# A change to a kernel

A Trainium2 kernel in raw Bass. Each change is traced through the code before it is run; then its result is given, and at the end why.

## The inputs

From the reference program:

~~~python
kernel_name = 'mk_adj_resnorm_d4_adj_r2_ac0af1'
~~~

The reference program's inputs, by name, type and shape:

~~~text
x: float32 [16, 512, 256]
adj: float32 [512, 512]
L0_gnn_weight: float32 [256, 256]
L0_gnn_bias: float32 [256]
L1_gnn_w_qkv: float32 [256, 768]
L1_gnn_w_proj: float32 [256, 256]
L1_gnn_b_proj: float32 [256]
L1_gnn_ln_gamma: float32 [256]
L1_gnn_ln_beta: float32 [256]
L2_gnn_w3_w: float32 [256, 512]
L2_gnn_w3_b: float32 [256]
L2_gnn_u3_w: float32 [256, 256]
L2_gnn_u3_b: float32 [256]
L2_gnn_w4_w: float32 [256, 512]
L2_gnn_w4_b: float32 [256]
L2_gnn_w5_w: float32 [256, 512]
L2_gnn_w5_b: float32 [256]
L2_gnn_u5_w: float32 [256, 256]
L2_gnn_u5_b: float32 [256]
L3_gnn_Wq: float32 [256, 256]
L3_gnn_bq: float32 [256]
L3_gnn_Wk: float32 [256, 256]
L3_gnn_bk: float32 [256]
L3_gnn_Wv: float32 [256, 256]
L3_gnn_bv: float32 [256]
L3_gnn_Wo: float32 [256, 256]
L3_gnn_bo: float32 [256]
~~~

## The kernel

This version passes the check below. Parts that the changes do not touch are left out, as marked.

~~~python
from contextlib import ExitStack
import concourse.bass as bass
from concourse import mybir
F32 = mybir.dt.float32
F32R = mybir.dt.float32r
BF16 = mybir.dt.bfloat16
ALU = mybir.AluOpType
ACT = mybir.ActivationFunctionType
AX_X = mybir.AxisListType.X
P = 128
BANKS = 8
STREAMS = 2
LN_EPS = 1e-5
MASKED = 3e38
FAR = 1e9
GRU_STEPS = 3
LEAD = 3
P_RING = 4
SPARE = 32
HI, LO = 0, 1
class Signal:
    def __init__(self, sem, steps):
        self.sem, self.steps, self.next = sem, list(steps), 0
    def at(self, step, it):
        return it * len(self.steps) + self.steps.index(step) + 1
    def raised_by(self, instruction, step):
        assert self.steps[self.next] == step, (self.sem, self.steps[self.next], step)
        self.next = (self.next + 1) % len(self.steps)
        instruction.then_inc(self.sem, 1)
def attention_step(layer, t, tiles, per_group):
    step = [("attend", layer, "scores", t + LEAD)] if t + LEAD < tiles else []
    step.append(("attend", layer, "transpose", t))
    if t % per_group == 2 and t >= per_group:
        step.append(("attend", layer, "values", t // per_group - 1))
    if t == tiles - 1:
        step.append(("attend", layer, "values", t // per_group))
    return step
def weave(steps, chain):
    out, n = [], 0
    for unit, follow in chain:
        if unit:
            out.append(unit)
        for step in steps[n:n + follow]:
            out += step
        n += follow
    for step in steps[n:]:
        out += step
    return out
def adj_resnorm_kernel(nc, x, adj, w0, b0, wqkv, wproj, bproj, gamma, beta, w3, w3b, u3, u3b, w4, w4b,
                       w5, w5b, u5, u5b, wq, bq, wk, bk, wv, bv, wo, bo, out):
    B, N, D = x.shape
    H = 8
    HD = D // H
    NT = N // P
    FT = D // P
    HG = P // HD
    G = H // HG
    HALVES = 2
    QH = N // HALVES
    QT = QH // P
    PASSES = B // STREAMS
    SCALE = float(HD) ** -0.5
    GROUP = HG * QT
    GROUPS = G * HALVES
    TILES = GROUPS * GROUP
    ALL = STREAMS * TILES
    js = range(STREAMS)
    def head(j):
        return [(("scale", j), 0), (("ax", j), 1), (("w0", j), 3), (("norm0", j), 2), (("x1T", j), 2),
                (("qkv", 1, j), 0)]
    def gated(j):
        chain = [(("proj1", j), 2), (("norm_o", j), 2), (("norm1", j), 2), (("x2T", j), 1)]
        for s in range(GRU_STEPS):
            chain += [(("adj_h", s, j), 0), (("gates", s, j), 1), (("update", s, j), 1), (("blend", s, 0, j), 1),
                      (("blend", s, 1, j), 1), (("hT", s, j), 1)]
        return chain + [(None, 1), (("norm2", j), 2), (("x3T", j), 1), (("qkv", 3, j), 0)]
    steps = {n: [attention_step(n, t, ALL, GROUP) for t in range(ALL)] for n in (1, 3)}
    ahead = {n: [("attend", n, "scores", t) for t in range(LEAD)] for n in (1, 3)}
    SCHEDULE = [unit for unit, _ in head(0)] + ahead[1]
    SCHEDULE += weave(steps[1][:TILES], head(1))
    SCHEDULE += weave(steps[1][TILES:], [(None, 3)] + gated(0))
    SCHEDULE += ahead[3]
    SCHEDULE += weave(steps[3][:TILES], gated(1))
    SCHEDULE += weave(steps[3][TILES:], [(None, 3), (("proj3", 0), 3), (("norm3", 0), 0)])
    SCHEDULE += [("proj3", 1), ("norm3", 1)]
    on_bank = [[] for _ in range(BANKS)]
    bank_of, is_open, at = {}, set(), 0
    def take(*name):
        nonlocal at
        while at in is_open:
            at = (at + 1) % BANKS
        on_bank[at].append(name)
        bank_of[name] = at
        at = (at + 1) % BANKS
    for unit in SCHEDULE:
        kind, j = unit[0], unit[-1]
        if kind in ("ax", "x1T", "x2T", "x3T", "w0", "proj1", "proj3"):
# ... lines 98 to 103 left out
        elif kind in ("adj_h", "hT"):
# ... lines 105 to 112 left out
    col, at = {}, 0
# ... lines 114 to 116 left out
    WC = at
    PLAIN = col["w3"]
    x_v = x.rearrange("b (t p) d -> b p t d", p=P)
    out_v = out.rearrange("b (t p) d -> b p t d", p=P)
    with ExitStack() as ctx:
        def sb(name, shape, dt=F32):
            return ctx.enter_context(nc.sbuf_tensor(name, shape, dt))
        def sem(name):
            return ctx.enter_context(nc.semaphore(name))
        bank = [ctx.enter_context(nc.psum_tensor(f"bank{i}", [P, 512], F32)) for i in range(BANKS)]
        W = sb("W", [P, 2, FT, WC], F32R)
        adjT = sb("adjT", [P, 2, NT, N], F32R)
        mask1 = sb("mask1", [P, NT, N], BF16)
        mask3 = sb("mask3", [P, NT, N])
        rows = sb("rows", [P, 6, D])
        cols = sb("cols", [P, 7, FT])
        ident = sb("ident", [P, P])
        dinv = sb("dinv", [P, 3, NT])
        power = sb("power", [P, NT])
        eps = sb("eps", [P, NT])
        ones = sb("ones", [P, QT * HG])
        spare = sb("spare", [P, SPARE])
        res = [sb(f"res{j}", [P, NT, D]) for j in js]
        vh = [sb(f"vh{j}", [P, NT * D]) for j in js]
        feat = [sb(f"feat{j}", [P, 2, FT, N], F32R) for j in js]
        qn = [sb(f"qn{j}", [P, 2, 2 * N], F32R) for j in js]
        ka = [sb(f"ka{j}", [P, 2, FT, N], F32R) for j in js]
        stats = [sb(f"stats{j}", [P, NT, 6]) for j in js]
        mv = [sb(f"mv{j}", [P, NT, 2]) for j in js]
        rstd = [sb(f"rstd{j}", [P, NT]) for j in js]
        gate_z32 = sb("gate_z32", [P, FT, N])
        gate_t32 = sb("gate_t32", [P, FT, N])
        PT = sb("PT", [P, 2 * HG * NT * QH])
        probs = sb("probs", [P, P_RING, N])
        least = sb("least", [P, P_RING])
        sums = sb("sums", [P, 2, QT * HG])
        recip = sb("recip", [P, 2, QT * HG])
        rsum = sb("rsum", [P, QT, HG * HD])
        o32 = sb("o32", [P, 2, QH])
        pt_v = PT[:, :].rearrange("p (b h k q) -> p b h k q", b=2, h=HG, k=NT)
        v_v = [vh[j][:, :].rearrange("p (t d) -> p t d", t=NT) for j in js]
        h_v = [vh[j][:, :].rearrange("p (f n) -> p f n", f=FT) for j in js]
        nat = [qn[j][:, :, :].rearrange("p s (t d) -> p s t d", t=NT) for j in js]
        q_v = [qn[j][:, :, :].rearrange("p s (g n) -> p s g n", g=G) for j in js]
        tz, tr, hv = [gate_z32] * STREAMS, [gate_t32] * STREAMS, [gate_t32] * STREAMS
        raw = PT[:, 0:FT * PLAIN].rearrange("p (k c) -> p k c", k=FT)
        raw_w = [PT[:, FT * PLAIN + i * FT * 2 * D:FT * PLAIN + (i + 1) * FT * 2 * D]
                 .rearrange("p (o c) -> p o c", o=FT) for i in range(3)]
        raw_u = [res[1][:, 0:FT, :], res[1][:, FT:2 * FT, :]]
        adj_n = probs
        def wide(r, n):
            return rows[:, r:r + 1, :].broadcast_to([P, n, D])
        full = [sem(f"bank{i}_full") for i in range(BANKS)]
        x_loaded = [sem(f"x_loaded{j}") for j in js]
        stored = [sem(f"stored{j}") for j in js]
# ... lines 172 to 193 left out
        def signals(name, steps):
            return [Signal(sem(f"{name}{j}"), steps) for j in js]
# ... lines 196 to 201 left out
        qk_lo = signals("qk_lo", qk_steps[1] + a_steps + qk_steps[3])
# ... lines 203 to 219 left out
        exped = Signal(sem("exped"), tiles_all)
        pt_act = Signal(sem("pt_act"), [f"{n}.{t}" for n in (1, 3) for t in range(0, STREAMS * TILES, 2)])
        pt_dve = Signal(sem("pt_dve"), [f"{n}.{t}" for n in (1, 3) for t in range(1, STREAMS * TILES, 2)])
        recip_ready = Signal(sem("recip_ready"), groups_all)
        rsum_ready = Signal(sem("rsum_ready"), groups_all)
        rb_ready = Signal(sem("rb_ready"), groups_all)
        o32_ready = Signal(sem("o32_ready"), groups_all)
# ... lines 227 to 249 left out
        def place(*name):
            return bank[bank_of[name]]
        def wait_free(pe, it, *name):
            uses = on_bank[bank_of[name]]
            n = uses.index(name)
            if n:
                sig, step = last_read(*uses[n - 1])
                pe.wait_ge(sig.sem, sig.at(step, it))
        def fill(instruction, *name):
            instruction.then_inc(full[bank_of[name]], 1)
        def wait_full(eng, it, *name):
            uses = on_bank[bank_of[name]]
            eng.wait_ge(full[bank_of[name]], it * len(uses) + uses.index(name) + 1)
        def tile_of(t):
            j, r = divmod(t, TILES)
            gh, r = divmod(r, GROUP)
            h, q = divmod(r, QT)
            return j, gh // HALVES, gh % HALVES, h, q
        block = ctx.enter_context(nc.Block())
        RAW_LOADS = 16 * (1 + 3 + 2 + 7 + 6 + 7)
        PREP_SPLIT = 18
        PREP_DVE = PREP_SPLIT + NT + 5
        DVE_MARKS = STREAMS * (5 * NT + NT + NT // 2 + GRU_STEPS * 2 * FT)
        @block.sync
        def _(sp):
            def raw_load(dst, src, **how):
                sp.dma_start(dst, src, **how).then_inc(raw_loaded, 16)
            raw_load(adj_n[:, :, :], adj.rearrange("(t p) m -> p t m", p=P))
            for i, w in enumerate((w3, w4, w5)):
                raw_load(raw_w[i], w.rearrange("(o p) c -> p o c", p=P))
            for i, w in enumerate((u3, u5)):
                raw_load(raw_u[i], w.rearrange("(o p) c -> p o c", p=P))
            for name, w in (("w0", w0), ("q1", wqkv), ("o1", wproj), ("q3", wq), ("k3", wk), ("v3", wv), ("o3", wo)):
                c = col[name]
                raw_load(raw[:, :, c:c + w.shape[1]], w.rearrange("(k p) c -> p k c", p=P))
            for i, b in enumerate((b0, bproj, gamma, beta, bv, bo)):
                raw_load(rows[:, i, :], b.partition_broadcast(P))
            for i, b in enumerate((bq, bk, w3b, u3b, w4b, w5b, u5b)):
                raw_load(cols[:, i, :], b.rearrange("(f p) -> p f", p=P),
                         allow_slow_non_contiguous=True)
            sp.wait_ge(prep_dve, PREP_DVE)
            def load(j, it):
                sp.dma_start(res[j][:, :, :], x_v[it * STREAMS + j]).then_inc(x_loaded[j], 16)
            def store(j, it):
                sp.wait_ge(norm_ready[j].sem, norm_ready[j].at(f"n3{NT - 1}", it))
                sp.dma_start(out_v[it * STREAMS + j], res[j][:, :, :]).then_inc(stored[j], 16)
            for j in js:
                load(j, 0)
            with sp.Fori(1, PASSES) as it:
                for j in js:
                    store(j, it - 1)
                    sp.wait_ge(stored[j], it * 16)
                    load(j, it)
            for j in js:
                store(j, PASSES - 1)
            for j in js:
                sp.wait_ge(stored[j], PASSES * 16)
        @block.gpsimd
        def _(pool):
            pool.memset(ident[:, :], 0.0).then_inc(prep_pool, 1)
            pool.memset(power[:, :], -0.5).then_inc(prep_pool, 1)
            pool.memset(eps[:, :], LN_EPS).then_inc(prep_pool, 1)
            pool.memset(ones[:, :], 1.0).then_inc(prep_pool, 1)
            pool.wait_ge(prep_pool, 4)
            pool.affine_select(out=ident[:, :], in_=ident[:, :], compare_op=ALU.not_equal, fill=1.0, base=0,
                               pattern=[[-1, P]], channel_multiplier=1).then_inc(prep_pool, 1)
            pool.wait_ge(prep_dve, 3)
            pool.tensor_tensor(dinv[:, 2, :], dinv[:, 1, :], power[:, :], ALU.pow).then_inc(prep_pool, 1)
            def rstds(j, tag, it):
                for tp in range(NT // 2):
                    step = f"{tag}{tp}"
                    sl = slice(2 * tp, 2 * tp + 2)
                    pool.wait_ge(var_ready[j].sem, var_ready[j].at(step, it))
                    i = pool.tensor_tensor(rstd[j][:, sl], mv[j][:, sl, 1], eps[:, sl], ALU.add)
                    var_eps[j].raised_by(i, step)
                    pool.wait_ge(var_eps[j].sem, var_eps[j].at(step, it))
                    i = pool.tensor_tensor(rstd[j][:, sl], rstd[j][:, sl], power[:, sl], ALU.pow)
                    rstd_ready[j].raised_by(i, step)
            def scale(j, it):
                pool.wait_ge(nat_lo[j].sem, nat_lo[j].at(f"x{NT - 1}", it))
                i = pool.tensor_tensor(res[j][:, :, :], res[j][:, :, :], wide(0, NT), ALU.add)
                biased[j].raised_by(i, "b0")
            def qkv(layer, j, it):
                pool.wait_ge(feat_lo[j].sem, feat_lo[j].at(f"x{layer}{FT - 1}", it))
                i = pool.tensor_tensor(res[j][:, :, :], res[j][:, :, :], wide(3 if layer == 1 else 5, NT), ALU.add)
                biased[j].raised_by(i, "beta" if layer == 1 else "bo")
            def proj1(j, it):
                rstds(j, "no", it)
                rstds(j, "n1", it)
            def gates(s, j, it):
                for f in range(FT):
                    pool.wait_ge(feat_hi[j].sem, feat_hi[j].at(f"r{s}{f}", it))
                    i = pool.tensor_tensor(feat[j][:, LO, f, :], tr[j][:, f, :],
                                           feat[j][:, HI, f, :].bitcast(F32), ALU.subtract)
                    gru_lo[j].raised_by(i, f"r{s}{f}")
            def hT(s, j, it):
                if s < GRU_STEPS - 1:
                    for f in range(FT):
                        pool.wait_ge(feat_hi[j].sem, feat_hi[j].at(f"h{s}{f}", it))
                        i = pool.tensor_tensor(feat[j][:, LO, f, :], h_v[j][:, f, :],
                                               feat[j][:, HI, f, :].bitcast(F32), ALU.subtract)
                        gru_lo[j].raised_by(i, f"h{s}{f}")
                else:
                    rstds(j, "n2", it)
            def attend(layer, what, t, it):
                if what == "transpose" and t % GROUP == GROUP - 1:
                    g = t // GROUP
                    pool.wait_ge(recip_ready.sem, recip_ready.at(f"{layer}.{g}", it))
                    if g:
                        wait_full(pool, it, "values", layer, g - 1)
                    i = pool.tensor_tensor(rsum[:, :, :].rearrange("p q (h d) -> p (q h) d", h=HG),
                                           recip[:, g % 2, :].unsqueeze(2).broadcast_to([P, QT * HG, HD]),
                                           ones[:, :].unsqueeze(2).broadcast_to([P, QT * HG, HD]), ALU.mult)
                    rsum_ready.raised_by(i, f"{layer}.{g}")
            with pool.Fori(0, PASSES) as it:
                for unit in SCHEDULE:
# ... lines 366 to 369 left out
                        rstds(*args, "n0", it)
                    elif kind == "qkv":
                        qkv(*args, it)
                    elif kind == "attend":
                        attend(*args, it)
                    elif kind == "proj1":
                        proj1(*args, it)
# ... lines 377 to 383 left out
        def _(act):
            act.wait_ge(prep_dve, 5)
            act.activation(W[:, HI, :, 0:PLAIN], raw, ACT.Copy).then_inc(prep_act, 1)
            for m in range(NT):
                act.wait_ge(prep_pe, m + 1)
                act.activation(adjT[:, HI, m, :], bank[m][:, :], ACT.Copy).then_inc(prep_act, 1)
            for i, name in enumerate(("w3", "w4", "w5", "u3", "u5")):
                act.wait_ge(prep_pe, NT + i + 1)
# ... lines 392 to 396 left out
            def evacuate_hi(j, it, name, steps, dst, bias=0.0):
                for i in range(2):
                    wait_full(act, it, *name, i)
                    b = bias if isinstance(bias, float) else bias[:, i:i + 1]
                    k = act.activation(dst(i), place(*name, i)[:, :], ACT.Identity, bias=b)
                    sig, step = steps(i)
                    sig.raised_by(k, step)
            def featured(j, it, name, tag):
                evacuate_hi(j, it, (name, j), lambda i: (feat_hi[j], f"{tag}{i}"), lambda i: feat[j][:, HI, i, :])
            def qkv(layer, j, it):
                for kind, dst in (("q", q_v[j]), ("k", ka[j])):
                    b = 0.0 if layer == 1 else cols[:, 0 if kind == "q" else 1, :]
                    evacuate_hi(j, it, (kind, layer, j), lambda i: (qk_hi[j], f"{kind}{layer}{i}"),
                                lambda i: dst[:, HI, i, :], bias=b)
            def attend(layer, what, t, it):
                if what == "scores":
                    j, g, half, h, q = tile_of(t)
                    grp = t // GROUP
                    act.wait_ge(shifted.sem, shifted.at(f"{layer}.{t}", it))
                    p = probs[:, t % P_RING, :]
                    k = act.activation(p, p, ACT.Exp, bias=least[:, t % P_RING:t % P_RING + 1], scale=-1.0,
                                       accum_out=sums[:, grp % 2, q * HG + h:q * HG + h + 1])
                    exped.raised_by(k, f"{layer}.{t}")
                elif what == "transpose":
                    if t % 2 == 0:
                        move_pt(act, layer, t, it)
                else:
                    j, gh = divmod(t, GROUPS)
                    sl = slice(gh % HALVES * QH, (gh % HALVES + 1) * QH)
                    wait_full(act, it, "values", layer, t)
                    k = act.activation(o32[:, t % 2, :], place("values", layer, t)[:, QH:2 * QH], ACT.Copy)
                    rb_ready.raised_by(k, f"{layer}.{t}")
                    act.wait_ge(o32_ready.sem, o32_ready.at(f"{layer}.{t}", it))
                    k = act.activation(feat[j][:, HI, gh // HALVES, sl], o32[:, t % 2, :], ACT.Copy)
                    feat_hi[j].raised_by(k, f"o{layer}{gh}")
            def move_pt(eng, layer, t, it):
                j, g, half, h, q = tile_of(t)
                grp = t // GROUP
                wait_full(eng, it, "transpose", layer, t)
                if grp >= 2:
                    wait_full(eng, it, "values", layer, grp - 2)
                dst = pt_v[:, grp % 2, h, :, q * P:(q + 1) * P]
                src = place("transpose", layer, t)[:, :].rearrange("p (k q) -> p k q", k=NT)
                k = eng.activation(dst, src, ACT.Copy)
                pt_act.raised_by(k, f"{layer}.{t}")
            def scale(j, it):
                act.wait_ge(x_loaded[j], it * 16 + 16)
                for t in range(NT):
                    k = act.activation(nat[j][:, HI, t, :], res[j][:, t, :], ACT.Copy, scale=dinv[:, 0, t:t + 1])
                    nat_hi[j].raised_by(k, f"x{t}")
            def x2T(j, it):
                for f in range(FT):
                    wait_full(act, it, "x2T", j, f)
                    k = act.activation(h_v[j][:, f, :], place("x2T", j, f)[:, :], ACT.Copy)
                    state[j].raised_by(k, f"x2_{f}")
                    k = act.activation(feat[j][:, HI, f, :], place("x2T", j, f)[:, :], ACT.Copy)
                    feat_hi[j].raised_by(k, f"x2{f}")
                k = act.activation(nat[j][:, HI, :, :], res[j][:, :, :], ACT.Copy)
                nat_hi[j].raised_by(k, "rows2")
            def gates(s, j, it):
                for kind, dst, c, sig in (("r", tr[j], 4, gate_r[j]), ("z", tz[j], 2, gate_z[j])):
                    for f in range(FT):
                        wait_full(act, it, f"{kind}{s}", j, f)
                        k = act.activation(dst[:, f, :], place(f"{kind}{s}", j, f)[:, :], ACT.Tanh,
                                           bias=cols[:, c, f:f + 1], scale=0.5)
                        sig.raised_by(k, f"{kind}{s}{f}")
                        if kind == "z":
                            act.wait_ge(reset[j].sem, reset[j].at(f"r{s}{f}", it))
                            k = act.activation(feat[j][:, HI, f, :], tr[j][:, f, :], ACT.Copy)
                            feat_hi[j].raised_by(k, f"r{s}{f}")
            def update(s, j, it):
                for f in range(FT):
                    wait_full(act, it, f"c{s}", j, f)
                    k = act.activation(hv[j][:, f, :], place(f"c{s}", j, f)[:, :], ACT.Tanh, bias=cols[:, 5, f:f + 1])
                    cand[j].raised_by(k, f"c{s}{f}")
# ... lines 472 to 482 left out
            with act.Fori(0, PASSES) as it:
                for unit in SCHEDULE:
# ... lines 485 to 488 left out
                        featured(*args, it, kind, kind[:2])
                    elif kind == "qkv":
                        qkv(*args, it)
                    elif kind == "attend":
                        attend(*args, it)
                    elif kind == "x2T":
                        x2T(*args, it)
# ... lines 496 to 505 left out
        def _(dve):
            def prep(instruction):
                instruction.then_inc(prep_dve, 1)
            dve.wait_ge(raw_loaded, RAW_LOADS)
            prep(dve.tensor_reduce(out=dinv[:, 0, :], in_=adj_n[:, :, :], axis=AX_X, op=ALU.add))
            dve.wait_ge(prep_dve, 1)
# ... lines 512 to 541 left out
            def apart():
                aparts[0] = (aparts[0] + 1) % SPARE
                dve.memset(spare[:, aparts[0]:aparts[0] + 1], 0.0)
            marks, o_added = [0], {}
            def mark(instruction):
                marks[0] += 1
                instruction.then_inc(dve_mark, 1)
                return marks[0]
            def wait_mark(m, it):
                dve.wait_ge(dve_mark, it * DVE_MARKS + m)
# ... lines 552 to 562 left out
            def featured(j, it, name, tag):
                evacuate_lo(j, it, (name, j), lambda i: (feat_hi[j], feat_lo[j], f"{tag}{i}"),
                            lambda i: feat[j][:, LO, i, :], lambda i: feat[j][:, HI, i, :])
# ... lines 566 to 576 left out
            def normalize(j, it, tag):
                for tp in range(NT // 2):
                    dve.wait_ge(rstd_ready[j].sem, rstd_ready[j].at(f"{tag}{tp}", it))
                    for t in (2 * tp, 2 * tp + 1):
                        k = dve.tensor_scalar(res[j][:, t, :], res[j][:, t, :], mv[j][:, t, 0:1],
                                              rstd[j][:, t:t + 1], ALU.subtract, ALU.mult)
                        norm_ready[j].raised_by(k, f"{tag}{t}")
            def qkv(layer, j, it):
                for kind, buf, r in (("q", q_v[j], 0), ("k", ka[j], 1)):
                    evacuate_lo(j, it, (kind, layer, j), lambda i: (qk_hi[j], qk_lo[j], f"{kind}{layer}{i}"),
                                lambda i: buf[:, LO, i, :], lambda i: buf[:, HI, i, :],
                                bias=None if layer == 1 else cols[:, r, :])
                for tp in range(NT // 2):
                    wait_full(dve, it, "v", layer, j, tp)
                    src = place("v", layer, j, tp)[:, :].rearrange("p (t d) -> p t d", t=2)
                    dst = v_v[j][:, 2 * tp:2 * tp + 2, :]
                    if layer == 1:
                        k = dve.tensor_copy(dst, src)
                    else:
                        k = dve.tensor_tensor(dst, src, wide(4, 2), ALU.add)
                    v_ready[j].raised_by(k, f"v{layer}{tp}")
            def attend(layer, what, t, it):
                if what == "scores":
                    j, g, half, h, q = tile_of(t)
                    mask = mask1 if layer == 1 else mask3
                    wait_full(dve, it, "scores", layer, t)
                    if t >= P_RING:
                        wait_full(dve, it, "transpose", layer, t - P_RING)
                    apart()
                    k = dve.tensor_tensor_reduce(
                        out=probs[:, t % P_RING, :], in0=place("scores", layer, t)[:, :],
                        in1=mask[:, half * QT + q, :], scale=1.0, scalar=3.4e38, op0=ALU.add, op1=ALU.min,
                        accum_out=least[:, t % P_RING:t % P_RING + 1])
                    shifted.raised_by(k, f"{layer}.{t}")
                elif what == "transpose":
                    j, g, half, h, q = tile_of(t)
                    grp = t // GROUP
                    if t % 2:
                        wait_full(dve, it, "transpose", layer, t)
                        if grp >= 2:
                            wait_full(dve, it, "values", layer, grp - 2)
                        k = dve.tensor_copy(pt_v[:, grp % 2, h, :, q * P:(q + 1) * P],
                                            place("transpose", layer, t)[:, :].rearrange("p (k q) -> p k q", k=NT))
                        pt_dve.raised_by(k, f"{layer}.{t}")
                    if t % GROUP == GROUP - 1:
                        dve.wait_ge(exped.sem, exped.at(f"{layer}.{t}", it))
                        k = dve.reciprocal(recip[:, grp % 2, :], sums[:, grp % 2, :])
                        recip_ready.raised_by(k, f"{layer}.{grp}")
                else:
                    j, gh = divmod(t, GROUPS)
                    sl = slice(gh % HALVES * QH, (gh % HALVES + 1) * QH)
                    dve.wait_ge(rb_ready.sem, rb_ready.at(f"{layer}.{t}", it))
                    k = dve.tensor_tensor(o32[:, t % 2, :], place("values", layer, t)[:, 0:QH], o32[:, t % 2, :],
                                          ALU.mult)
                    o32_ready.raised_by(k, f"{layer}.{t}")
                    dve.wait_ge(feat_hi[j].sem, feat_hi[j].at(f"o{layer}{gh}", it))
                    k = dve.tensor_tensor(feat[j][:, LO, gh // HALVES, sl], o32[:, t % 2, :],
                                          feat[j][:, HI, gh // HALVES, sl].bitcast(F32), ALU.subtract)
                    feat_lo[j].raised_by(k, f"o{layer}{gh}")
            def residual(j, it, name, tag, after):
                dve.wait_ge(*after)
                for tp in range(NT // 2):
                    wait_full(dve, it, name, j, tp)
                    for i, t in enumerate((2 * tp, 2 * tp + 1)):
                        k = dve.tensor_tensor(res[j][:, t, :], place(name, j, tp)[:, i * D:(i + 1) * D],
                                              res[j][:, t, :], ALU.add)
                        summed[j].raised_by(k, f"{tag}{t}")
                    moments(j, it, tag, tp, res[j], summed[j])
            def scale(j, it):
                for t in range(NT):
                    dve.wait_ge(nat_hi[j].sem, nat_hi[j].at(f"x{t}", it))
                    k = dve.scalar_tensor_tensor(nat[j][:, LO, t, :], res[j][:, t, :], dinv[:, 0, t:t + 1],
                                                 nat[j][:, HI, t, :].bitcast(F32), ALU.mult, ALU.subtract)
                    nat_lo[j].raised_by(k, f"x{t}")
            def w0_norm(j, it):
                dve.wait_ge(biased[j].sem, biased[j].at("b0", it))
                for tp in range(NT // 2):
                    wait_full(dve, it, "w0", j, tp)
                    for i, t in enumerate((2 * tp, 2 * tp + 1)):
                        k = dve.scalar_tensor_tensor(res[j][:, t, :], place("w0", j, tp)[:, i * D:(i + 1) * D],
                                                     dinv[:, 0, t:t + 1], res[j][:, t, :], ALU.mult, ALU.add)
                        summed[j].raised_by(k, f"n0{t}")
                    moments(j, it, "n0", tp, res[j], summed[j])
            def proj1(j, it):
                for tp in range(NT // 2):
                    sl = slice(2 * tp, 2 * tp + 2)
                    wait_full(dve, it, "proj1", j, tp)
                    k = dve.tensor_tensor(v_v[j][:, sl, :],
                                          place("proj1", j, tp)[:, :].rearrange("p (t d) -> p t d", t=2),
                                          wide(1, 2), ALU.add)
                    o_ready[j].raised_by(k, f"o{tp}")
                for tp in range(NT // 2):
                    moments(j, it, "no", tp, v_v[j], o_ready[j])
                dve.wait_ge(biased[j].sem, biased[j].at("beta", it))
                for tp in range(NT // 2):
                    sl = slice(2 * tp, 2 * tp + 2)
                    o_added[j, tp] = mark(dve.tensor_tensor(res[j][:, sl, :], res[j][:, sl, :], v_v[j][:, sl, :],
                                                            ALU.add))
# ... lines 675 to 688 left out
            def x2T(j, it):
                dve.wait_ge(nat_hi[j].sem, nat_hi[j].at("rows2", it))
                k = dve.tensor_tensor(nat[j][:, LO, :, :], res[j][:, :, :], nat[j][:, HI, :, :].bitcast(F32),
                                      ALU.subtract)
                nat_lo[j].raised_by(k, "rows2")
                featured(j, it, "x2T", "x2")
            def gates(s, j, it):
                for f in range(FT):
                    dve.wait_ge(gate_r[j].sem, gate_r[j].at(f"r{s}{f}", it))
                    k = dve.scalar_tensor_tensor(tr[j][:, f, :], tr[j][:, f, :], 1.0, h_v[j][:, f, :],
                                                 ALU.add, ALU.mult)
                    reset[j].raised_by(k, f"r{s}{f}")
# ... lines 701 to 721 left out
            with dve.Fori(0, PASSES) as it:
                for unit in SCHEDULE:
# ... lines 724 to 729 left out
                        w0_norm(*args, it)
                    elif kind == "qkv":
                        qkv(*args, it)
                    elif kind == "attend":
                        attend(*args, it)
                    elif kind == "proj1":
                        proj1(*args, it)
# ... lines 737 to 752 left out
                        residual(j, it, "proj3", "n3", (biased[j].sem, biased[j].at("bo", it)))
# ... lines 754 to 757 left out
        def _(pe):
# ... lines 759 to 775 left out
            def product(dst, a, b, start, stop):
                pe.matmul(dst, a(HI), b(LO), start=start, stop=False)
                pe.matmul(dst, a(HI), b(HI), start=False, stop=False)
                return pe.matmul(dst, a(LO), b(HI), start=False, stop=stop)
            def wait_sig(sig, step, it):
                pe.wait_ge(sig.sem, sig.at(step, it))
            def weight(name, kt, o=None):
                c = col[name]
                if o is None:
                    return lambda s: W[:, s, kt, c:c + D]
                return lambda s: W[:, s, kt, c + o * P:c + (o + 1) * P]
# ... lines 787 to 808 left out
            def col_product(dst, src, w, o, start, stop):
                for kt in range(FT):
                    k = product(dst, weight(w, kt, o), lambda s: src[:, s, kt, :], start and kt == 0,
                                stop and kt == FT - 1)
                return k
            def rows_to_features(j, it, name, tag):
                for f in range(FT):
                    wait_free(pe, it, name, j, f)
                    for t in range(NT):
                        if f == 0:
                            wait_sig(norm_ready[j], f"{tag}{t}", it)
                        k = pe.transpose(place(name, j, f)[:, t * P:(t + 1) * P], res[j][:, t, f * P:(f + 1) * P],
                                         ident[:, :])
                    fill(k, name, j, f)
            def qkv(layer, j, it):
                wait_sig(feat_lo[j], f"x{layer}{FT - 1}", it)
                for kind in "qk":
                    for g in range(G):
                        wait_free(pe, it, kind, layer, j, g)
                        fill(col_product(place(kind, layer, j, g)[:, :], feat[j], f"{kind}{layer}", g, True, True),
                             kind, layer, j, g)
                row_product(it, ("v", layer, j), feat[j], f"v{layer}", lambda tp: ())
            def attend(layer, what, t, it):
                wait_free(pe, it, what, layer, t)
                dst = place(what, layer, t)
                if what == "scores":
                    j, g, half, h, q = tile_of(t)
                    if t % TILES == 0:
                        wait_sig(qk_lo[j], f"k{layer}{G - 1}", it)
                    rs = slice(HD * h, HD * (h + 1))
                    cs = slice((half * QT + q) * P, (half * QT + q + 1) * P)
                    k = product(dst[:, :], lambda s: q_v[j][rs, s, g, cs], lambda s: ka[j][rs, s, g, :],
                                True, True)
                elif what == "transpose":
                    wait_sig(exped, f"{layer}.{t}", it)
                    for m in range(NT):
                        k = pe.transpose(dst[:, m * P:(m + 1) * P], probs[:, t % P_RING, m * P:(m + 1) * P],
                                         ident[:, :])
                else:
                    j, gh = divmod(t, GROUPS)
                    g = gh // HALVES
                    last = (t + 1) * GROUP - 1
                    if gh == 0:
                        wait_sig(v_ready[j], f"v{layer}{NT // 2 - 1}", it)
                    wait_sig(rsum_ready, f"{layer}.{t}", it)
                    for q in range(QT):
                        pe.transpose(dst[:, QH + q * P:QH + (q + 1) * P], rsum[:, q, :], ident[:, :])
                    wait_sig(pt_act, f"{layer}.{last - 1}", it)
                    wait_sig(pt_dve, f"{layer}.{last}", it)
                    for m in range(NT):
                        for h in range(HG):
                            c = (g * HG + h) * HD
                            k = pe.matmul(dst[h * HD:(h + 1) * HD, 0:QH], v_v[j][:, m, c:c + HD],
                                          pt_v[:, t % 2, h, m, :], start=(m == 0), stop=(m == NT - 1))
                fill(k, what, layer, t)
            def gates(s, j, it):
                for kind in "zr":
                    for o in range(FT):
                        wait_free(pe, it, f"{kind}{s}", j, o)
                        if kind == "z" and o == 0:
                            if s == 0:
                                wait_sig(feat_lo[j], f"x2{FT - 1}", it)
                            else:
                                wait_sig(gru_lo[j], f"h{s - 1}{FT - 1}", it)
                        col_product(place(f"{kind}{s}", j, o)[:, :], feat[j], "u3", o, True, False)
                wait_sig(qk_lo[j], f"a{s}{FT - 1}", it)
                for kind, w in (("r", "w4"), ("z", "w3")):
                    for o in range(FT):
                        fill(col_product(place(f"{kind}{s}", j, o)[:, :], ka[j], w, o, False, True),
                             f"{kind}{s}", j, o)
                for o in range(FT):
                    wait_free(pe, it, f"c{s}", j, o)
                    col_product(place(f"c{s}", j, o)[:, :], ka[j], "w5", o, True, False)
            def update(s, j, it):
                wait_sig(gru_lo[j], f"r{s}{FT - 1}", it)
                for o in range(FT):
                    fill(col_product(place(f"c{s}", j, o)[:, :], feat[j], "u5", o, False, True), f"c{s}", j, o)
# ... lines 886 to 925 left out
_INS = ['x', 'adj', 'L0_gnn_weight', 'L0_gnn_bias', 'L1_gnn_w_qkv', 'L1_gnn_w_proj', 'L1_gnn_b_proj',
# ... lines 927 to 929 left out
def kernel(**inputs):
# ... lines 931 to 935 left out
    arrays, args = {}, []
    for name in _INS:
        a = _np.ascontiguousarray(inputs[name])
        arrays[f"in_{name}_dram"] = a
        args.append(nc.dram_tensor(f"in_{name}_dram", a.shape, _mybir.dt.from_np(a.dtype), kind="ExternalInput").ap())
    shape = inputs["x"].shape
    args.append(nc.dram_tensor("out_dram", shape, _mybir.dt.float32, kind="ExternalOutput").ap())
# ... lines 943 to 946 left out
~~~

## The check

Each version is built for the chip and then run in the instruction-level simulator with its race detector on. The run must end, and the outputs must be finite and agree with the reference within bounds. A version can fail by a data race, a semaphore race, a deadlock, NaN or inf, wrong values, a read of memory that it has not written, or a refusal by the build. The simulator fills memory that was never written with NaN and refuses most reads of bytes that still belong to an earlier tile.

## Change 1, to the kernel above

~~~diff
--- before.py
+++ after.py
@@ -15,7 +15,9 @@
 FAR = 1e9
 GRU_STEPS = 3
 LEAD = 3
-P_RING = 4
+STACK_LEAD = 3
+P_RING = 3
+PT_RING = 6
 SPARE = 32
 HI, LO = 0, 1
 class Signal:
@@ -27,8 +29,14 @@
         assert self.steps[self.next] == step, (self.sem, self.steps[self.next], step)
         self.next = (self.next + 1) % len(self.steps)
         instruction.then_inc(self.sem, 1)
-def attention_step(layer, t, tiles, per_group):
+def attention_step(layer, t, tiles, per_group, per_head):
     step = [("attend", layer, "scores", t + LEAD)] if t + LEAD < tiles else []
+    ahead = t + LEAD + STACK_LEAD
+    if ahead % per_head == 0:
+        if ahead < tiles:
+            step.append(("stack", layer, ahead // per_head))
+        elif layer == 1:
+            step.append(("stack", 3, (ahead - tiles) // per_head))
     step.append(("attend", layer, "transpose", t))
     if t % per_group == 2 and t >= per_group:
         step.append(("attend", layer, "values", t // per_group - 1))
@@ -72,17 +80,18 @@
         chain = [(("proj1", j), 2), (("norm_o", j), 2), (("norm1", j), 2), (("x2T", j), 1)]
         for s in range(GRU_STEPS):
             chain += [(("adj_h", s, j), 0), (("gates", s, j), 1), (("update", s, j), 1), (("blend", s, 0, j), 1),
-                      (("blend", s, 1, j), 1), (("hT", s, j), 1)]
-        return chain + [(None, 1), (("norm2", j), 2), (("x3T", j), 1), (("qkv", 3, j), 0)]
-    steps = {n: [attention_step(n, t, ALL, GROUP) for t in range(ALL)] for n in (1, 3)}
+                      (("blend", s, 1, j), 0), (("hT", s, j), 1)]
+        return chain + [(("norm2", j), 2), (("x3T", j), 1), (("qkv", 3, j), 0)]
+    steps = {n: [attention_step(n, t, ALL, GROUP, QT) for t in range(ALL)] for n in (1, 3)}
     ahead = {n: [("attend", n, "scores", t) for t in range(LEAD)] for n in (1, 3)}
-    SCHEDULE = [unit for unit, _ in head(0)] + ahead[1]
+    first_heads = [("stack", 1, r) for r in range((LEAD + STACK_LEAD) // QT)]
+    SCHEDULE = [unit for unit, _ in head(0)] + first_heads + ahead[1]
     SCHEDULE += weave(steps[1][:TILES], head(1))
     SCHEDULE += weave(steps[1][TILES:], [(None, 3)] + gated(0))
     SCHEDULE += ahead[3]
     SCHEDULE += weave(steps[3][:TILES], gated(1))
-    SCHEDULE += weave(steps[3][TILES:], [(None, 3), (("proj3", 0), 3), (("norm3", 0), 0)])
-    SCHEDULE += [("proj3", 1), ("norm3", 1)]
+    SCHEDULE += weave(steps[3][TILES:], [(None, 3), (("proj3", 0), 3), (("norm3", 0), 6), (("store", 0), 4), (("load", 0), 0)])
+    SCHEDULE += [("proj3", 1), ("norm3", 1), ("store", 1), ("load", 1)]
     on_bank = [[] for _ in range(BANKS)]
     bank_of, is_open, at = {}, set(), 0
     def take(*name):
@@ -128,8 +137,8 @@
         adjT = sb("adjT", [P, 2, NT, N], F32R)
         mask1 = sb("mask1", [P, NT, N], BF16)
         mask3 = sb("mask3", [P, NT, N])
-        rows = sb("rows", [P, 6, D])
-        cols = sb("cols", [P, 7, FT])
+        rows = sb("rows", [P, 5, D])
+        cols = sb("cols", [P, 8, FT])
         ident = sb("ident", [P, P])
         dinv = sb("dinv", [P, 3, NT])
         power = sb("power", [P, NT])
@@ -137,7 +146,7 @@
         ones = sb("ones", [P, QT * HG])
         spare = sb("spare", [P, SPARE])
         res = [sb(f"res{j}", [P, NT, D]) for j in js]
-        vh = [sb(f"vh{j}", [P, NT * D]) for j in js]
+        vh = sb("vh", [P, STREAMS, NT * D])
         feat = [sb(f"feat{j}", [P, 2, FT, N], F32R) for j in js]
         qn = [sb(f"qn{j}", [P, 2, 2 * N], F32R) for j in js]
         ka = [sb(f"ka{j}", [P, 2, FT, N], F32R) for j in js]
@@ -146,24 +155,26 @@
         rstd = [sb(f"rstd{j}", [P, NT]) for j in js]
         gate_z32 = sb("gate_z32", [P, FT, N])
         gate_t32 = sb("gate_t32", [P, FT, N])
-        PT = sb("PT", [P, 2 * HG * NT * QH])
+        PT = sb("PT", [P, PT_RING * NT * QH])
+        q_stack = sb("q_stack", [P, HG, QH], F32R)
+        k_stack = sb("k_stack", [P, HG, N], F32R)
         probs = sb("probs", [P, P_RING, N])
         least = sb("least", [P, P_RING])
         sums = sb("sums", [P, 2, QT * HG])
         recip = sb("recip", [P, 2, QT * HG])
         rsum = sb("rsum", [P, QT, HG * HD])
         o32 = sb("o32", [P, 2, QH])
-        pt_v = PT[:, :].rearrange("p (b h k q) -> p b h k q", b=2, h=HG, k=NT)
-        v_v = [vh[j][:, :].rearrange("p (t d) -> p t d", t=NT) for j in js]
-        h_v = [vh[j][:, :].rearrange("p (f n) -> p f n", f=FT) for j in js]
+        pt_v = PT[:, :].rearrange("p (r k q) -> p r k q", r=PT_RING, k=NT)
+        v_v = [vh[:, j, :].rearrange("p (t d) -> p t d", t=NT) for j in js]
+        h_v = [vh[:, j, :].rearrange("p (f n) -> p f n", f=FT) for j in js]
+        STACK = 3 * HD
         nat = [qn[j][:, :, :].rearrange("p s (t d) -> p s t d", t=NT) for j in js]
         q_v = [qn[j][:, :, :].rearrange("p s (g n) -> p s g n", g=G) for j in js]
         tz, tr, hv = [gate_z32] * STREAMS, [gate_t32] * STREAMS, [gate_t32] * STREAMS
         raw = PT[:, 0:FT * PLAIN].rearrange("p (k c) -> p k c", k=FT)
-        raw_w = [PT[:, FT * PLAIN + i * FT * 2 * D:FT * PLAIN + (i + 1) * FT * 2 * D]
-                 .rearrange("p (o c) -> p o c", o=FT) for i in range(3)]
+        raw_w = [gate_z32, gate_t32, res[0][:, :, :].rearrange("p (o t) d -> p o (t d)", o=FT)]
         raw_u = [res[1][:, 0:FT, :], res[1][:, FT:2 * FT, :]]
-        adj_n = probs
+        adj_n = vh[:, :, :].rearrange("p j (h m) -> p (j h) m", m=N)
         def wide(r, n):
             return rows[:, r:r + 1, :].broadcast_to([P, n, D])
         full = [sem(f"bank{i}_full") for i in range(BANKS)]
@@ -220,6 +231,9 @@
         exped = Signal(sem("exped"), tiles_all)
         pt_act = Signal(sem("pt_act"), [f"{n}.{t}" for n in (1, 3) for t in range(0, STREAMS * TILES, 2)])
         pt_dve = Signal(sem("pt_dve"), [f"{n}.{t}" for n in (1, 3) for t in range(1, STREAMS * TILES, 2)])
+        runs_all = [f"{n}.{r}" for n in (1, 3) for r in range(ALL // QT)]
+        stacked_act = Signal(sem("stacked_act"), runs_all)
+        stacked_dve = Signal(sem("stacked_dve"), runs_all)
         recip_ready = Signal(sem("recip_ready"), groups_all)
         rsum_ready = Signal(sem("rsum_ready"), groups_all)
         rb_ready = Signal(sem("rb_ready"), groups_all)
@@ -265,8 +279,23 @@
             gh, r = divmod(r, GROUP)
             h, q = divmod(r, QT)
             return j, gh // HALVES, gh % HALVES, h, q
+        def stack(eng, signal, parts, copy, layer, run, it):
+            j, g, half, h, _ = tile_of(run * QT)
+            eng.wait_ge(qk_lo[j].sem, qk_lo[j].at(f"k{layer}{g}", it))
+            if run >= HG:
+                wait_full(eng, it, "scores", layer, (run - HG) * QT + QT - 1)
+            elif layer == 3:
+                wait_full(eng, it, "scores", 1, ALL - (HG - run) * QT + QT - 1)
+            rows_in = slice(HD * h, HD * (h + 1))
+            for keys, i, s in parts:
+                rows_out = slice(HD * i, HD * (i + 1))
+                if not keys:
+                    k = copy(q_stack[rows_out, h, :], q_v[j][rows_in, s, g, half * QH:(half + 1) * QH].bitcast(F32))
+                elif half == 0:
+                    k = copy(k_stack[rows_out, h, :], ka[j][rows_in, s, g, :].bitcast(F32))
+            signal.raised_by(k, f"{layer}.{run}")
         block = ctx.enter_context(nc.Block())
-        RAW_LOADS = 16 * (1 + 3 + 2 + 7 + 6 + 7)
+        RAW_LOADS = 16 * (1 + 3 + 2 + 7 + 5 + 8)
         PREP_SPLIT = 18
         PREP_DVE = PREP_SPLIT + NT + 5
         DVE_MARKS = STREAMS * (5 * NT + NT + NT // 2 + GRU_STEPS * 2 * FT)
@@ -276,15 +305,15 @@
                 sp.dma_start(dst, src, **how).then_inc(raw_loaded, 16)
             raw_load(adj_n[:, :, :], adj.rearrange("(t p) m -> p t m", p=P))
             for i, w in enumerate((w3, w4, w5)):
-                raw_load(raw_w[i], w.rearrange("(o p) c -> p o c", p=P))
+                raw_load(raw_w[i][:, :, :], w.rearrange("(o p) c -> p o c", p=P))
             for i, w in enumerate((u3, u5)):
                 raw_load(raw_u[i], w.rearrange("(o p) c -> p o c", p=P))
             for name, w in (("w0", w0), ("q1", wqkv), ("o1", wproj), ("q3", wq), ("k3", wk), ("v3", wv), ("o3", wo)):
                 c = col[name]
                 raw_load(raw[:, :, c:c + w.shape[1]], w.rearrange("(k p) c -> p k c", p=P))
-            for i, b in enumerate((b0, bproj, gamma, beta, bv, bo)):
+            for i, b in enumerate((b0, bproj, gamma, beta, bo)):
                 raw_load(rows[:, i, :], b.partition_broadcast(P))
-            for i, b in enumerate((bq, bk, w3b, u3b, w4b, w5b, u5b)):
+            for i, b in enumerate((bq, bk, w3b, u3b, w4b, w5b, u5b, bv)):
                 raw_load(cols[:, i, :], b.rearrange("(f p) -> p f", p=P),
                          allow_slow_non_contiguous=True)
             sp.wait_ge(prep_dve, PREP_DVE)
@@ -293,15 +322,20 @@
             def store(j, it):
                 sp.wait_ge(norm_ready[j].sem, norm_ready[j].at(f"n3{NT - 1}", it))
                 sp.dma_start(out_v[it * STREAMS + j], res[j][:, :, :]).then_inc(stored[j], 16)
+            def one_pass(it, more):
+                for unit in SCHEDULE:
+                    kind, args = unit[0], unit[1:]
+                    if kind == "store":
+                        store(*args, it)
+                    elif kind == "load" and more:
+                        j, = args
+                        sp.wait_ge(stored[j], it * 16 + 16)
+                        load(j, it + 1)
             for j in js:
                 load(j, 0)
-            with sp.Fori(1, PASSES) as it:
-                for j in js:
-                    store(j, it - 1)
-                    sp.wait_ge(stored[j], it * 16)
-                    load(j, it)
-            for j in js:
-                store(j, PASSES - 1)
+            with sp.Fori(0, PASSES - 1) as it:
+                one_pass(it, True)
+            one_pass(PASSES - 1, False)
             for j in js:
                 sp.wait_ge(stored[j], PASSES * 16)
         @block.gpsimd
@@ -331,7 +365,7 @@
                 biased[j].raised_by(i, "b0")
             def qkv(layer, j, it):
                 pool.wait_ge(feat_lo[j].sem, feat_lo[j].at(f"x{layer}{FT - 1}", it))
-                i = pool.tensor_tensor(res[j][:, :, :], res[j][:, :, :], wide(3 if layer == 1 else 5, NT), ALU.add)
+                i = pool.tensor_tensor(res[j][:, :, :], res[j][:, :, :], wide(3 if layer == 1 else 4, NT), ALU.add)
                 biased[j].raised_by(i, "beta" if layer == 1 else "bo")
             def proj1(j, it):
                 rstds(j, "no", it)
@@ -427,15 +461,14 @@
                     k = act.activation(o32[:, t % 2, :], place("values", layer, t)[:, QH:2 * QH], ACT.Copy)
                     rb_ready.raised_by(k, f"{layer}.{t}")
                     act.wait_ge(o32_ready.sem, o32_ready.at(f"{layer}.{t}", it))
-                    k = act.activation(feat[j][:, HI, gh // HALVES, sl], o32[:, t % 2, :], ACT.Copy)
+                    k = act.activation(feat[j][:, HI, gh // HALVES, sl], o32[:, t % 2, :], ACT.Identity,
+                                       bias=0.0 if layer == 1 else cols[:, 7, gh // HALVES:gh // HALVES + 1])
                     feat_hi[j].raised_by(k, f"o{layer}{gh}")
             def move_pt(eng, layer, t, it):
                 j, g, half, h, q = tile_of(t)
                 grp = t // GROUP
                 wait_full(eng, it, "transpose", layer, t)
-                if grp >= 2:
-                    wait_full(eng, it, "values", layer, grp - 2)
-                dst = pt_v[:, grp % 2, h, :, q * P:(q + 1) * P]
+                dst = pt_v[:, t // QT % PT_RING, :, q * P:(q + 1) * P]
                 src = place("transpose", layer, t)[:, :].rearrange("p (k q) -> p k q", k=NT)
                 k = eng.activation(dst, src, ACT.Copy)
                 pt_act.raised_by(k, f"{layer}.{t}")
@@ -489,6 +522,9 @@
                         featured(*args, it, kind, kind[:2])
                     elif kind == "qkv":
                         qkv(*args, it)
+                    elif kind == "stack":
+                        stack(act, stacked_act, [(False, 0, HI), (False, 1, HI)],
+                              lambda dst, src: act.activation(dst, src, ACT.Copy), *args, it)
                     elif kind == "attend":
                         attend(*args, it)
                     elif kind == "x2T":
@@ -590,10 +626,7 @@
                     wait_full(dve, it, "v", layer, j, tp)
                     src = place("v", layer, j, tp)[:, :].rearrange("p (t d) -> p t d", t=2)
                     dst = v_v[j][:, 2 * tp:2 * tp + 2, :]
-                    if layer == 1:
-                        k = dve.tensor_copy(dst, src)
-                    else:
-                        k = dve.tensor_tensor(dst, src, wide(4, 2), ALU.add)
+                    k = dve.tensor_copy(dst, src)
                     v_ready[j].raised_by(k, f"v{layer}{tp}")
             def attend(layer, what, t, it):
                 if what == "scores":
@@ -613,9 +646,7 @@
                     grp = t // GROUP
                     if t % 2:
                         wait_full(dve, it, "transpose", layer, t)
-                        if grp >= 2:
-                            wait_full(dve, it, "values", layer, grp - 2)
-                        k = dve.tensor_copy(pt_v[:, grp % 2, h, :, q * P:(q + 1) * P],
+                        k = dve.tensor_copy(pt_v[:, t // QT % PT_RING, :, q * P:(q + 1) * P],
                                             place("transpose", layer, t)[:, :].rearrange("p (k q) -> p k q", k=NT))
                         pt_dve.raised_by(k, f"{layer}.{t}")
                     if t % GROUP == GROUP - 1:
@@ -630,8 +661,10 @@
                                           ALU.mult)
                     o32_ready.raised_by(k, f"{layer}.{t}")
                     dve.wait_ge(feat_hi[j].sem, feat_hi[j].at(f"o{layer}{gh}", it))
-                    k = dve.tensor_tensor(feat[j][:, LO, gh // HALVES, sl], o32[:, t % 2, :],
-                                          feat[j][:, HI, gh // HALVES, sl].bitcast(F32), ALU.subtract)
+                    bias = 0.0 if layer == 1 else cols[:, 7, gh // HALVES:gh // HALVES + 1]
+                    k = dve.scalar_tensor_tensor(feat[j][:, LO, gh // HALVES, sl], o32[:, t % 2, :], bias,
+                                                 feat[j][:, HI, gh // HALVES, sl].bitcast(F32),
+                                                 ALU.add, ALU.subtract)
                     feat_lo[j].raised_by(k, f"o{layer}{gh}")
             def residual(j, it, name, tag, after):
                 dve.wait_ge(*after)
@@ -730,6 +763,9 @@
                         w0_norm(*args, it)
                     elif kind == "qkv":
                         qkv(*args, it)
+                    elif kind == "stack":
+                        stack(dve, stacked_dve, [(False, 2, LO), (True, 0, HI), (True, 1, LO), (True, 2, HI)],
+                              dve.tensor_copy, *args, it)
                     elif kind == "attend":
                         attend(*args, it)
                     elif kind == "proj1":
@@ -833,12 +869,11 @@
                 dst = place(what, layer, t)
                 if what == "scores":
                     j, g, half, h, q = tile_of(t)
-                    if t % TILES == 0:
-                        wait_sig(qk_lo[j], f"k{layer}{G - 1}", it)
-                    rs = slice(HD * h, HD * (h + 1))
-                    cs = slice((half * QT + q) * P, (half * QT + q + 1) * P)
-                    k = product(dst[:, :], lambda s: q_v[j][rs, s, g, cs], lambda s: ka[j][rs, s, g, :],
-                                True, True)
+                    if q == 0:
+                        wait_sig(stacked_act, f"{layer}.{t // QT}", it)
+                        wait_sig(stacked_dve, f"{layer}.{t // QT}", it)
+                    k = pe.matmul(dst[:, :], q_stack[0:STACK, h, q * P:(q + 1) * P], k_stack[0:STACK, h, :],
+                                  start=True, stop=True)
                 elif what == "transpose":
                     wait_sig(exped, f"{layer}.{t}", it)
                     for m in range(NT):
@@ -859,7 +894,7 @@
                         for h in range(HG):
                             c = (g * HG + h) * HD
                             k = pe.matmul(dst[h * HD:(h + 1) * HD, 0:QH], v_v[j][:, m, c:c + HD],
-                                          pt_v[:, t % 2, h, m, :], start=(m == 0), stop=(m == NT - 1))
+                                          pt_v[:, (t * HG + h) % PT_RING, m, :], start=(m == 0), stop=(m == NT - 1))
                 fill(k, what, layer, t)
             def gates(s, j, it):
                 for kind in "zr":
~~~

### Trace

1. Hunks, in order.
- Constants: `P_RING` goes from 4 to 3; `PT_RING = 6` and `STACK_LEAD = 3` are new.
- `attention_step` emits `("stack", layer, run)` units. In `gated`, `weave` follow counts drop, and `store`/`load` become units.
- `rows` goes to 5 rows and `cols` to 8. `vh` is one tensor, and `PT` shrinks to a ring of 6. `q_stack` and `k_stack` are new.
- `raw_w` moves to `gate_z32`, `gate_t32` and `res[0]`; `adj_n` moves to `vh`.
- `stacked_act`, `stacked_dve` and `stack()` are new, and `RAW_LOADS` is rewritten.
- SP walks the schedule in `one_pass`.
- Pool reads `wide(4)` for bo.
- `bv` is added at the values output, on ACT and DVE, and no longer to v.
- `move_pt` and DVE's PT copy lose their values waits.
- Scores become a single matmul with K = 96, and the values product reads `(t * HG + h) % PT_RING`.

2. Sizes. `[P, 512]` banks holding two D columns give D = 256 and N = 512. So FT = 2, NT = 4, HD = 32, HG = 4, G = 2, QH = 256, QT = 2, GROUP = 8, TILES = 32, ALL = 64. There are 32 runs per layer.

3. Is there SBUF space? Plain width is 9·256 = 2304 columns, plus 5·256 gives WC = 3584, taking each gate weight as D columns.
- W 57344, adjT 16384, masks 12288, rows 5120: 91136.
- cols, ident, dinv, power, eps, ones, spare: 816, giving 91952.
- res 8192, vh 8192, feat 16384, qn 16384, ka 16384: 157488.
- stats, mv, rstd 288; gates 8192; PT 24576; stacks 4096 + 8192: 202832.
- probs 6144, least/sums/recip 140, rsum 1024, o32 2048: 212188.

The Trainium skill's SBUF page gives about 208 KiB usable, roughly 212,800 bytes. The remainder is about 600. Rounding the small tensors up to 32 bytes costs about 100. It fits narrowly; the earlier version came to about 211150 by the same sum.

4. Preparation aliases. `raw` needs 2·2304 = 4608 floats, and PT has 6·4·256 = 6144. `raw_w` pieces are [P, 2, 512] each; `res[0]` viewed as `p (o t) d -> p o (t d)` gives that shape. `adj_n` is [P, 4, 512] from [P, 2, 1024]. Who overwrites them first? `res[0]` is loaded after `sp.wait_ge(prep_dve, PREP_DVE)`, the guard that `res[1]` has for u3 and u5, which are converted after w5. `vh` is first written by DVE after the v bank is full, and the gate tiles by ACT after the gate banks are full. PE reaches both after its preparation. Loads: 1+3+2+7+5+8 = 26, equal to the old 26. The preparation body is partly left out and stays unjudged.

5. Does a stack unit come after the qkv it needs? Run 0 to 2 of layer 1 are `first_heads`; step t emits run (t+6)/2, so t = 0 gives run 3, needed by scores 6 in step 3. Runs of stream 1 start at t = 26, and `head(1)` ends after 8 steps. Layer 3 run 0 comes at layer 1 t = 58; the chain's follows are 3+7+12+3 = 25, so qkv(3, 0) stands before t = 57. For stream 1 of layer 3, 7+12+3 = 22 steps against t = 26. All sources exist. Signal order 1.0..1.31, 3.0..3.31 matches emission.

6. What does `stack` wait for? `qk_lo` at `k{layer}{g}` follows q low halves on DVE, which themselves follow ACT's high halves. Slot h was last used by run − 4: `wait_full("scores", layer, (run - HG) * QT + QT - 1)`. Run 4 waits tile 1, run 31 waits tile 55. Layer 3 run 0 waits layer 1 tile 64−8+1 = 57, run 3 tile 63. Layer 1 runs 0 to 3 in the next pass have no score wait; `k10` low half follows PE's k product, issued after scores 3.63, and PE matmuls complete in program order. Keys are copied only at half 0 and survive the half 1 runs, since the next key copy into slot h, four runs after that, waits for them.

7. One increment for two or four copies: can the last finish before an earlier one? The skill's PSUM page says the ScalarE and VectorE queues are strict FIFO. The same holds across signals: ACT's rewrite of `sums` is ordered after DVE's `reciprocal` by a later `shifted`. The increment is on the last copy actually issued in each case, including half 1 where the key copies are skipped.

8. New readers of qn and ka. ACT reads q HI and DVE reads q LO; `nat` HI is rewritten by ACT and LO by DVE in the printed lines, each after PE's fills behind that stream's last scores, which waited on `stacked_act` and `stacked_dve`. DVE reads ka HI, which ACT later rewrites from adjacency banks. PE fills those after the last scores of that stream, which waited on `stacked_dve`. Ordered.

9. Arithmetic and legality. Rows are qHI, qHI, qLO against kHI, kLO, kHI: the same three products. Copies start at partitions 0, 32, 64 or 96, 32 partitions each, and have one tensor input; outputs are F32R. `q_stack[0:96, h, q*P..]` by `k_stack[0:96, h, :]` gives 128 × 512, one bank.

10. `P_RING = 3` with `LEAD = 3`: DVE's scores t+3 now wait transpose t, which PE issues after scores t+3. Is that a cycle? PE's scores t+3 need stacks and a free bank. Transpose t needs `exped` t, from an earlier unit, and a bank whose prior use is earlier than scores t+3, as banks rotate with the open ones skipped. Nothing there needs DVE to pass scores t+3. DVE then proceeds to its stack. At t = 60 scores are exhausted; layer 3 tiles 0 to 2 follow PE's transpose 1.63. No cycle. `least` is covered by the same wait, since transpose t follows `exped` t.

11. PT ring without values waits. Group g's first slot, run 4g, is overwritten by run 4g+6, tile 8g+12. Values g is issued in step 8g+10. The copy of tile 8g+12 waits its transpose, later on PE than values g, so the reads are done. Middle: g = 2, run 8, slot 2, overwritten by run 14, tile 28; values 2 is in step 26. End: run 30 at tile 60 takes slot 0 from run 24; values 6 stands at step 58. Layer 3 starts after values 7 in step 63. The index `(t*4 + h) % 6` equals run % 6.

12. bv: softmax rows sum to one after the reciprocal, so adding it after normalization is equal. Column 7 with f = g matches partition h·HD + d. HI is the rounded sum and LO the same sum less HI. Row 4 is now bo, and the printed readers agree.

13. SP: trip count is PASSES − 1 as before; each trip stores it, waits `it * 16 + 16`, loads it+1. The last pass stores only; the final wait is PASSES·16. Chain 3+3+6+4 = 16 fits within 32 steps. Dispatch chains are partly left out; no printed branch catches the new kinds wrongly.

14. Weighing. The riskiest new access is the PT overwrite without a values wait, closed by `wait_full(eng, it, "transpose", layer, t)` and PE order; next are the roughly 600 spare bytes. No fault was found on the printed lines, so the forecast is a pass.

Verdict before the run: it passes the check (chance of passing: 84 in 100).

### Result

The version passed the check.

## Why change 1 passed

A near version failed with a data race:

~~~text
RaceCondition: Serialization hazard (Pool instruction with Q7 core 2 writing SBUF partitions 32-47 then Pool instruction with Q7 core 0 writing SBUF partitions 32-47): the earlier instruction is Pool instruction #17 and engine Pool is only synchronized with Pool instructions through #16 when the current instruction issues; two Q7 cores both reading, or both writing, the same 16 SBUF partitions at the same time can corrupt data and hang the Pool engine (seen on trn2 hardware). Make the Pool engine wait for the earlier instruction's completion before it issues the current one.
Earlier instruction:
[cut]
~~~

From that version to this one (the hunks that bear on the fault; one other is left out):

~~~diff
--- before.py
+++ after.py
@@ -81,6 +81,6 @@
         for s in range(GRU_STEPS):
             chain += [(("adj_h", s, j), 0), (("gates", s, j), 1), (("update", s, j), 1), (("blend", s, 0, j), 1),
-                      (("blend", s, 1, j), 1), (("hT", s, j), 1)]
-        return chain + [(None, 1), (("norm2", j), 2), (("x3T", j), 1), (("qkv", 3, j), 0)]
+                      (("blend", s, 1, j), 0), (("hT", s, j), 1)]
+        return chain + [(("norm2", j), 2), (("x3T", j), 1), (("qkv", 3, j), 0)]
     steps = {n: [attention_step(n, t, ALL, GROUP, QT) for t in range(ALL)] for n in (1, 3)}
     ahead = {n: [("attend", n, "scores", t) for t in range(LEAD)] for n in (1, 3)}
@@ -233,5 +233,5 @@
         pt_dve = Signal(sem("pt_dve"), [f"{n}.{t}" for n in (1, 3) for t in range(1, STREAMS * TILES, 2)])
         runs_all = [f"{n}.{r}" for n in (1, 3) for r in range(ALL // QT)]
-        stacked_pool = Signal(sem("stacked_pool"), runs_all)
+        stacked_act = Signal(sem("stacked_act"), runs_all)
         stacked_dve = Signal(sem("stacked_dve"), runs_all)
         recip_ready = Signal(sem("recip_ready"), groups_all)
@@ -291,8 +291,7 @@
                 rows_out = slice(HD * i, HD * (i + 1))
                 if not keys:
-                    k = copy(q_stack[rows_out, h, :], q_v[j][rows_in, s, g, half * QH:(half + 1) * QH].bitcast(F32),
-                             rows_in)
+                    k = copy(q_stack[rows_out, h, :], q_v[j][rows_in, s, g, half * QH:(half + 1) * QH].bitcast(F32))
                 elif half == 0:
-                    k = copy(k_stack[rows_out, h, :], ka[j][rows_in, s, g, :].bitcast(F32), rows_in)
+                    k = copy(k_stack[rows_out, h, :], ka[j][rows_in, s, g, :].bitcast(F32))
             signal.raised_by(k, f"{layer}.{run}")
         block = ctx.enter_context(nc.Block())
@@ -361,6 +360,4 @@
                     i = pool.tensor_tensor(rstd[j][:, sl], rstd[j][:, sl], power[:, sl], ALU.pow)
                     rstd_ready[j].raised_by(i, step)
-            def copy(dst, src, rows_in):
-                return pool.tensor_tensor(dst, src, ones[rows_in, 0:1].broadcast_to(src.shape), ALU.mult)
             def scale(j, it):
                 pool.wait_ge(nat_lo[j].sem, nat_lo[j].at(f"x{NT - 1}", it))
@@ -408,7 +405,4 @@
                     elif kind == "qkv":
                         qkv(*args, it)
-                    elif kind == "stack":
-                        stack(pool, stacked_pool, [(False, 0, HI), (False, 1, HI)],
-                              copy, *args, it)
                     elif kind == "attend":
                         attend(*args, it)
@@ -529,4 +523,7 @@
                     elif kind == "qkv":
                         qkv(*args, it)
+                    elif kind == "stack":
+                        stack(act, stacked_act, [(False, 0, HI), (False, 1, HI)],
+                              lambda dst, src: act.activation(dst, src, ACT.Copy), *args, it)
                     elif kind == "attend":
                         attend(*args, it)
@@ -874,5 +871,5 @@
                     j, g, half, h, q = tile_of(t)
                     if q == 0:
-                        wait_sig(stacked_pool, f"{layer}.{t // QT}", it)
+                        wait_sig(stacked_act, f"{layer}.{t // QT}", it)
                         wait_sig(stacked_dve, f"{layer}.{t // QT}", it)
                     k = pe.matmul(dst[:, :], q_stack[0:STACK, h, q * P:(q + 1) * P], k_stack[0:STACK, h, :],
~~~

The stack copies move 32 partitions to another start, such as `q_stack[rows_out, h, :]` at partition 32. The near version ran the two q-high copies on Pool with `pool.tensor_tensor`. By the message, Q7 cores of two Pool instructions must not write the same 16 partitions unordered, and cores are counted from each operand's start. Core 2 on partitions 32-47 fits an instruction starting at 0 and wider than 32. Core 0 there fits the copy whose `rows_out` starts at 32. The message does not name the code lines, so the pair is likely a full-width Pool instruction and that copy. `stack` waits on `qk_lo` and `full`, never on a preceding Pool instruction.

The passing version issues these copies with `act.activation(dst, src, ACT.Copy)` and raises `stacked_act`. Every Pool operand printed now starts at partition 0, so a core keeps its own partitions.

The schedule is the other tight place. Layer 3 run 0 is stacked in step 58. The chain before `("qkv", 3, j)` now follows 3+7+12+3 = 25 steps, so qkv stands before step 57. The near version counted 3+7+15+1+3 = 29, placing it before step 61. DVE would then wait for a `qk_lo` increment later on its own queue: a deadlock by the schedule, which the message shown does not report.

On a chip. No chip run of this version is shown, and a pass in the simulator leaves that open.

The trace in hindsight. The forecast was right. Step 5 closed the riskiest schedule margin, and steps 6, 10 and 11 closed the slot reuse. No step asked which engine may make copies that shift partitions, so the rule behind the near failure was never weighed.
Step 10 is false in "At t = 60 scores are exhausted": `t + LEAD < tiles` still gives scores 63 at t = 60, and exhaustion starts at t = 61.
Step 4 left the preparation body unjudged, and step 13 rested partly on left-out dispatch lines. The result settles for the build that the 212188-byte sum of step 3 fits, and for the simulator the preparation aliases and the dispatch.

To carry over. When a unit is woven ahead of its use, recount the steps before the unit that raises its signal.
